# A change to a kernel

A Trainium2 kernel in Tile for eight cores. Each change is traced through the code before it is run; then its result is given, and at the end why.

## The reference

~~~python
import numpy as np
import jax
import jax.numpy as jnp
def _softmax(x, axis=-1):
    return jax.nn.softmax(x, axis=axis)
def _gelu(x):
    return jax.nn.gelu(x, approximate=True)
def _silu(x):
    return jax.nn.silu(x)
def _sigmoid(x):
    return jax.nn.sigmoid(x)
def _layernorm(x, axis=-1, eps=1e-05):
    m = jnp.mean(x, axis=axis, keepdims=True)
    v = jnp.var(x, axis=axis, keepdims=True)
    return (x - m) / jnp.sqrt(v + eps)
def _scatter_add(tgt, idx, src, axis=0):
    return tgt.at[idx].add(src)
def _segment_sum(src, seg, n):
    return jax.ops.segment_sum(src, seg, n)
kernel_name = 'mk_adaln_ffn_d1_seqx_r8_a5725b'
def setup_float32(seed: int=0):
    np.random.seed(seed)
    _w = jnp.asarray
    def _rec_inputs():
        import jax
        import jax.numpy as jnp
        _rk = jax.random.key(0)
        x = -0.000125 + 0.9999 * jax.random.normal(jax.random.fold_in(_rk, 1), (32, 128, 128), jnp.float32)
        _lenS = 128 - jax.random.randint(jax.random.fold_in(_rk, 7), (32,), 0, max(1, 128 // 4) + 1, jnp.int32)
        _lenS2 = 128 - jax.random.randint(jax.random.fold_in(_rk, 8), (32,), 0, max(1, 128 // 4) + 1, jnp.int32)
        cond_1024 = -0.00493535 + 1.00056 * jax.random.normal(jax.random.fold_in(_rk, 11), (32, 128), jnp.float32)
        return (x, cond_1024)
    x, cond_1024 = _rec_inputs()
    def _L0_cond_setup():
        import jax, jax.numpy as jnp
        import numpy as np
        import math
        N, T, D, H = (64, 64, 128, 128)
        key = jax.random.key(0)
        k1, k2, k3, k4 = jax.random.split(key, 4)
        x = jax.random.normal(k1, (N, T, D), dtype=jnp.float32)
        h0 = jax.random.normal(k2, (N, H), dtype=jnp.float32)
        Wx = jax.random.normal(k3, (D, 4 * H), dtype=jnp.float32) / math.sqrt(D)
        Wh = jax.random.normal(k4, (H, 4 * H), dtype=jnp.float32) / math.sqrt(H)
        b = jnp.zeros((4 * H,), dtype=jnp.float32)
        return {'x': x, 'h0': h0, 'Wx': Wx, 'Wh': Wh, 'b': b}
    _L0_cond_all = _L0_cond_setup()
    _L0_cond_in = {k: v for k, v in _L0_cond_all.items() if k in ('Wx', 'Wh', 'b')}
    del _L0_cond_all
    def _L0_ffn_setup():
        import jax, jax.numpy as jnp
        import numpy as np
        D, H, O, E, TOPK = (128, 512, 128, 8, 2)
        B, S = (4, 128)
        key = jax.random.key(0)
        ks = jax.random.split(key, 12)
        std = 0.02
        return {'hidden_states': jax.random.normal(ks[0], (B, S, D), dtype=jnp.float32), 'norm_weight': jnp.ones((D,), dtype=jnp.float32), 'router_w': jax.random.normal(ks[1], (E, D), dtype=jnp.float32) * std, 'sw1': jax.random.normal(ks[2], (D, H), dtype=jnp.float32) * (1.0 / np.sqrt(D)), 'sb1': jnp.zeros((H,), dtype=jnp.float32), 'sw2': jax.random.normal(ks[3], (H, O), dtype=jnp.float32) * (1.0 / np.sqrt(H)), 'sb2': jnp.zeros((O,), dtype=jnp.float32), 'ew1': jax.random.normal(ks[4], (E, D, H), dtype=jnp.float32) * (1.0 / np.sqrt(D)), 'eb1': jnp.zeros((E, H), dtype=jnp.float32), 'ew2': jax.random.normal(ks[5], (E, H, O), dtype=jnp.float32) * (1.0 / np.sqrt(H)), 'eb2': jnp.zeros((E, O), dtype=jnp.float32)}
    _L0_ffn_all = _L0_ffn_setup()
    _L0_ffn_in = {k: v for k, v in _L0_ffn_all.items() if k in ('norm_weight', 'router_w', 'sw1', 'sb1', 'sw2', 'sb2', 'ew1', 'eb1', 'ew2', 'eb2')}
    del _L0_ffn_all
    return {'x': x, 'cond_1024': cond_1024, 'L0_cond_Wx': _L0_cond_in['Wx'], 'L0_cond_Wh': _L0_cond_in['Wh'], 'L0_cond_b': _L0_cond_in['b'], 'L0_ffn_norm_weight': _L0_ffn_in['norm_weight'], 'L0_ffn_router_w': _L0_ffn_in['router_w'], 'L0_ffn_sw1': _L0_ffn_in['sw1'], 'L0_ffn_sb1': _L0_ffn_in['sb1'], 'L0_ffn_sw2': _L0_ffn_in['sw2'], 'L0_ffn_sb2': _L0_ffn_in['sb2'], 'L0_ffn_ew1': _L0_ffn_in['ew1'], 'L0_ffn_eb1': _L0_ffn_in['eb1'], 'L0_ffn_ew2': _L0_ffn_in['ew2'], 'L0_ffn_eb2': _L0_ffn_in['eb2']}
def reference_float32(x, cond_1024, L0_cond_Wx, L0_cond_Wh, L0_cond_b, L0_ffn_norm_weight, L0_ffn_router_w, L0_ffn_sw1, L0_ffn_sb1, L0_ffn_sw2, L0_ffn_sb2, L0_ffn_ew1, L0_ffn_eb1, L0_ffn_ew2, L0_ffn_eb2):
    import jax
    import jax.numpy as jnp
    def _L0_cond_ref(x, h0, Wx, Wh, b):
        import jax, jax.numpy as jnp
        import numpy as np
        import math
        N, T, D, H = (64, 64, 128, 128)
        Hdim = h0.shape[1]
        c0 = jnp.zeros_like(h0)
        xW = jnp.einsum('ntd,dk->tnk', x, Wx) + b
        def step(carry, xw_t):
            prev_h, prev_c = carry
            a = xw_t + prev_h @ Wh
            i = jax.nn.sigmoid(a[:, :Hdim])
            f = jax.nn.sigmoid(a[:, Hdim:2 * Hdim])
            o = jax.nn.sigmoid(a[:, 2 * Hdim:3 * Hdim])
            g = jnp.tanh(a[:, 3 * Hdim:])
            next_c = f * prev_c + i * g
            next_h = o * jnp.tanh(next_c)
            return ((next_h, next_c), next_h)
        _, hs = jax.lax.scan(step, (h0, c0), xW)
        return jnp.transpose(hs, (1, 0, 2))
    def _L0_ffn_ref(hidden_states, norm_weight, router_w, sw1, sb1, sw2, sb2, ew1, eb1, ew2, eb2):
        import jax, jax.numpy as jnp
        import numpy as np
        D, H, O, E, TOPK = (128, 512, 128, 8, 2)
        B, S = (4, 128)
        b, s, d = hidden_states.shape
        var = jnp.mean(jnp.square(hidden_states), axis=-1, keepdims=True)
        normed = hidden_states * jax.lax.rsqrt(var + 1e-08) * norm_weight
        shared = jnp.maximum(normed @ sw1 + sb1, 0.0) @ sw2 + sb2
        flat = normed.reshape(-1, d)
        T = flat.shape[0]
        probs = jax.nn.sigmoid(flat @ router_w.T)
        scores, idx = jax.lax.top_k(probs, TOPK)
        w = scores / (jnp.sum(scores, axis=-1, keepdims=True) + 1e-06)
        comb = jnp.zeros((T, E), dtype=flat.dtype)
        comb = comb.at[jnp.arange(T)[:, None], idx].add(w)
        h = jnp.maximum(jnp.einsum('td,edh->teh', flat, ew1) + eb1[None, :, :], 0.0)
        eo = jnp.einsum('teh,eho->teo', h, ew2) + eb2[None, :, :]
        routed = jnp.einsum('teo,te->to', eo, comb)
        return shared + routed.reshape(b, s, -1)
    x = x + _L0_ffn_ref(_L0_cond_ref(x, cond_1024, L0_cond_Wx, L0_cond_Wh, L0_cond_b), L0_ffn_norm_weight, L0_ffn_router_w, L0_ffn_sw1, L0_ffn_sb1, L0_ffn_sw2, L0_ffn_sb2, L0_ffn_ew1, L0_ffn_eb1, L0_ffn_ew2, L0_ffn_eb2)
    return x
_drawn_inputs = setup_float32
def setup_float32(seed=0):
    import zlib
    import numpy as np
    out = dict(_drawn_inputs(seed))
    spreads = {'L0_cond_b': (0.0, 0.1),
     'L0_ffn_norm_weight': (1.0, 0.2),
     'L0_ffn_sb1': (0.0, 0.1),
     'L0_ffn_sb2': (0.0, 0.1),
     'L0_ffn_eb1': (0.0, 0.1),
     'L0_ffn_eb2': (0.0, 0.1)}
    factors = {}
    for name, (base, spread) in spreads.items():
        noise = np.random.default_rng([zlib.crc32(name.encode()), seed]).standard_normal(out[name].shape)
        drawn = base * np.exp(spread * noise) if base else spread * noise
        out[name] = jnp.asarray(drawn.astype(out[name].dtype))
    for name, factor in factors.items():
        out[name] = (out[name] * factor).astype(out[name].dtype)
    return out
def setup_inputs():
    return {k: jnp.asarray(v).astype(jnp.bfloat16) for k, v in setup_float32(0).items()}
def reference(**inputs):
    out = reference_float32(**{k: v.astype(jnp.float32) for k, v in inputs.items()})
    return jax.tree.map(lambda v: v.astype(jnp.bfloat16), out)
~~~

## The kernel

This version passes the check below.

~~~python
import numpy as np
import ml_dtypes
import concourse.bass as bass
from concourse import mybir
from concourse.kernels.custom_comms.mesh import tile_mesh_allgather_device
ACT = mybir.ActivationFunctionType
ALU = mybir.AluOpType
F32, BF16, F16, I32 = mybir.dt.float32, mybir.dt.bfloat16, mybir.dt.float16, mybir.dt.int32
B, T = 4, 128
W, L, S = 24, 4, 26
GROUPS = [(0, 9), (9, 9), (18, 8)]
N = W + L
TP = W + L * S
TOL = 2.0 ** -8
E, H, D, C = 8, 512, 128, 4
def input_shard_spec():
    cores = ("core_a", "core_b", "hbm")
    return {"x": (cores, None, None), "cond_1024": (cores, None)}
def kernel(tc, ins, outs):
    nc = tc.nc
    x, out = ins["x"], outs[0]
    pe, act, dve, pool, sp = nc.tensor, nc.scalar, nc.vector, nc.gpsimd, nc.sync
    with tc.sbuf_pool(name="const", bufs=1) as cp, \
            tc.sbuf_pool(name="work", bufs=3) as wp, \
            tc.sbuf_pool(name="h1p", bufs=3) as hp:
        act.preload_act_table_set("sigmoid_and_others")
        xN = cp.tile([128, B, D], BF16, name="xN")
        sp.dma_start(out=xN[:], in_=x[:, :, :].rearrange("b t d -> t b d"))
        ident_d = nc.inline_tensor(np.eye(128, dtype=ml_dtypes.bfloat16), name="ident")
        ident = cp.tile([128, 128], BF16, name="identity")
        sp.dma_start(out=ident[:], in_=ident_d[:, :])
        wx = cp.tile([128, 512], BF16, name="wx")
        act.dma_start(out=wx[:], in_=ins["L0_cond_Wx"][:, :])
        wh = cp.tile([128, 512], BF16, name="wh")
        act.dma_start(out=wh[:], in_=ins["L0_cond_Wh"][:, :])
        RM = max(n for _, n in GROUPS) * B
        KB = 512 // (4 * RM)
        selv = np.zeros((4, 4, KB * RM), np.float32)
        selv[0, 0] = 0.5
        selv[1, 1] = 0.5
        selv[2, 3] = 0.5
        selv[3, 2] = 1.0
        sel_d = nc.inline_tensor(selv.reshape(4, -1).astype(ml_dtypes.bfloat16), name="sel")
        sel = cp.tile([128, 4, KB, RM], BF16, name="sel_t")
        brow = cp.tile([128, 128], BF16, name="brow")
        pool.memset(sel[:], 0.0)
        pool.memset(brow[:], 0.0)
        sp.dma_start(out=sel[0:4].rearrange("p g k r -> p (g k r)"), in_=sel_d[:, :])
        sp.dma_start(out=brow[0:4, :], in_=ins["L0_cond_b"][:].rearrange("(g d) -> g d", g=4))
        cond = cp.tile([B, D], BF16, name="cond")
        act.dma_start(out=cond[:], in_=ins["cond_1024"][:, :])
        w1 = cp.tile([128, E + 1, H], BF16, name="w1")
        sp.dma_start(out=w1[:, 0:E, :], in_=ins["L0_ffn_ew1"][:, :, :].rearrange("e d h -> d e h"))
        sp.dma_start(out=w1[:, E, :], in_=ins["L0_ffn_sw1"][:, :])
        w2 = cp.tile([128, E + 1, C, D], BF16, name="w2")
        sp.dma_start(out=w2[:, 0:E], in_=ins["L0_ffn_ew2"][:, :, :].rearrange("e (p c) o -> p e c o", c=C))
        sp.dma_start(out=w2[:, E], in_=ins["L0_ffn_sw2"][:, :].rearrange("(p c) o -> p c o", c=C))
        b1b = cp.tile([128, E + 1, C], BF16, name="b1b")
        sp.dma_start(out=b1b[:, 0:E], in_=ins["L0_ffn_eb1"][:, :].rearrange("e (p c) -> p e c", c=C))
        sp.dma_start(out=b1b[:, E], in_=ins["L0_ffn_sb1"][:].rearrange("(p c) -> p c", c=C))
        b2 = cp.tile([E + 1, D], BF16, name="b2")
        sp.dma_start(out=b2[0:E, :], in_=ins["L0_ffn_eb2"][:, :])
        sp.dma_start(out=b2[E:E + 1, :], in_=ins["L0_ffn_sb2"][:].rearrange("(a o) -> a o", a=1))
        rw = cp.tile([E, D], BF16, name="rw")
        sp.dma_start(out=rw[:], in_=ins["L0_ffn_router_w"][:, :])
        nwb = cp.tile([128, 1], BF16, name="nwb")
        sp.dma_start(out=nwb[:], in_=ins["L0_ffn_norm_weight"][:].rearrange("(p a) -> p a", a=1))
        wxs = cp.tile([128, 512], BF16, name="wxs")
        dve.tensor_scalar(wxs[:, 0:384], wx[:, 0:384], 0.5, None, ALU.mult)
        dve.tensor_copy(wxs[:, 384:512], wx[:, 384:512])
        whs = cp.tile([128, 512], BF16, name="whs")
        dve.tensor_scalar(whs[:, 0:384], wh[:, 0:384], 0.25, None, ALU.mult)
        dve.tensor_scalar(whs[:, 384:512], wh[:, 384:512], 0.5, None, ALU.mult)
        gcol = [slice(0, 128), slice(128, 256), slice(384, 512), slice(256, 384)]
        xT = cp.tile([128, B, TP], BF16, name="xT")
        if TP > T:
            pool.memset(xT[:, :, T:TP], 0.0)
        hnat, hsave, csave, cfin = [], [], [], []
        for g, (s0, n) in enumerate(GROUPS):
            hnat.append(cp.tile([128, B, L * (n - 1) + N], F16, name=f"hnat{g}"))
            hsave.append(cp.tile([128, B, n], F16, name=f"hsave{g}"))
            csave.append(cp.tile([128, B, n], F32, name=f"csave{g}"))
        def cell(bank4, hrhs, c_in, out_h, tag, R, shape):
            for g in range(4):
                pe.matmul(bank4(g, g + 1), whs[:, gcol[g]], hrhs, start=False, stop=True, skip_group_check=True)
            nst = wp.tile([128, 4, R], F32, name=f"st{tag}")
            act.activation(c_in[:, 0:3, :], bank4(0, 3), ACT.Tanh)
            og = wp.tile([128, R], F32, name=f"og{tag}")
            act.activation(og[:], bank4(3, 4), ACT.Tanh)
            pr = wp.tile([128, 2, R], F32, name=f"pr{tag}")
            dve.scalar_tensor_tensor(pr[:], c_in[:, 0:2, :], 1.0, c_in[:, 2:4, :], ALU.add, ALU.mult)
            dve.scalar_tensor_tensor(nst[:, 3, :], pr[:, 1, :], 0.5, pr[:, 0, :], ALU.mult, ALU.add)
            tcell = wp.tile([128, R], F32, name=f"tc{tag}")
            act.activation(tcell[:], nst[:, 3, :], ACT.Tanh, scale=0.5)
            dve.scalar_tensor_tensor(out_h, shape(og[:]), 1.0, shape(tcell[:]), ALU.add, ALU.mult)
            return nst
        with tc.psum_pool(name="px", bufs=1) as px, tc.psum_pool(name="pg", bufs=2) as pg:
            xps = px.tile([128, B, T], BF16, name="xps", tag="m")
            for b in range(B):
                pe.transpose(xps[:, b, :], xN[:, b, :], ident[:])
            dve.tensor_copy(xT[:, :, 0:T], xps[:])
            cps = px.tile([128, B], BF16, name="cps", tag="m")
            pe.transpose(cps[:], cond[:], ident[0:B, 0:B])
            h0 = cp.tile([128, B], F16, name="h0")
            dve.tensor_scalar(h0[:], cps[:], 2.0, None, ALU.mult)
            rps = px.tile([128, E], BF16, name="rps", tag="m")
            pe.transpose(rps[:], rw[:], ident[0:E, 0:E])
            rT = cp.tile([128, E], BF16, name="rT")
            dve.tensor_copy(rT[:], rps[:])
            banks = {}
            blocks = [(k0, min(KB, N - k0)) for k0 in range(0, N, KB)]
            def xpart(g, i):
                s0, n = GROUPS[g]
                R = n * B
                k0, m = blocks[i]
                bank = pg.tile([128, 4, KB, R], F32, name=f"bank{g}")
                banks[g, i] = bank
                pe.matmul(bank[:], brow[:], sel[:, :, :, 0:R], start=True, stop=False, skip_group_check=True)
                base = xT[:, 0:B, L * s0 + k0:L * s0 + k0 + m]
                rhs = bass.AP(base.tensor, base.offset, [base.ap[0], [1, m], [TP, B], [L, n]])
                for q in range(4):
                    pe.matmul(bank[:, q, 0:m, :], wxs[:, gcol[q]], rhs, start=False, stop=False,
                              skip_group_check=True)
            sts, hprev = [], []
            for g, (s0, n) in enumerate(GROUPS):
                st = wp.tile([128, 4, n * B], F32, name=f"st{g}")
                dve.memset(st[:, 3, :], 0.0)
                sts.append(st)
                hz = cp.tile([128, B, n], F16, name=f"hz{g}")
                pool.memset(hz[:], 0.0)
                if g == 0:
                    dve.tensor_copy(hz[:, :, 0], h0[:])
                hprev.append(hz[:])
                xpart(g, 0)
            for g in range(len(GROUPS)):
                xpart(g, 1)
            for i, (k0, m) in enumerate(blocks):
                for kk in range(m):
                    k = k0 + kk
                    for g, (s0, n) in enumerate(GROUPS):
                        bank = banks[g, i]
                        hv = hnat[g][:, :, k:k + L * (n - 1) + 1:L]
                        sts[g] = cell(lambda a, z: (bank[:, a, kk, :] if z == a + 1 else bank[:, a:z, kk, :]),
                                      hprev[g], sts[g], hv, g, n * B,
                                      lambda a: a.rearrange("p (b s) -> p b s", b=B))
                        hprev[g] = hv
                        if k == W - 1:
                            pool.tensor_copy(hsave[g][:], hv)
                            pool.tensor_copy(csave[g][:], sts[g][:, 3, :].rearrange("p (b s) -> p b s", b=B))
                if i + 2 < len(blocks):
                    for g in range(len(GROUPS)):
                        xpart(g, i + 2)
            for g, (s0, n) in enumerate(GROUPS):
                cfin.append(sts[g][:, 3, :].rearrange("p (b s) -> p b s", b=B))
        b1 = cp.tile([128, E + 1, C], F32, name="b1")
        pool.tensor_copy(b1[:], b1b[:])
        nws = cp.tile([128, 1], F32, name="nws")
        pool.tensor_scalar(nws[:], nwb[:], float(np.sqrt(128.0)), None, ALU.mult)
        ones = cp.tile([128, 128], BF16, name="ones")
        pool.memset(ones[:], 1.0)
        mhalf = cp.tile([128, 4], F32, name="mhalf")
        pool.memset(mhalf[:], -0.5)
        res = cp.tile([128, B, D], BF16, name="res")
        def ffn(pieces, tag, pz, po, pm):
            sq = cp.tile([128, B, T], BF16, name=f"sq{tag}")
            for lo, hi, src in pieces:
                dve.tensor_tensor(sq[:, :, lo:hi], src, src, ALU.mult)
            sps = pm.tile([128, 4], F32, name="sps", tag="m")
            for j in range(4):
                pe.matmul(sps[:, j:j + 1], sq[:, j, :], ones[:, 0:1], start=True, stop=True)
            ssum = cp.tile([128, 4], F32, name=f"ssum{tag}")
            dve.tensor_scalar(ssum[:], sps[:], 128 * 4e-8, None, ALU.add)
            rtok = cp.tile([128, 4], F32, name=f"rtok{tag}")
            pool.tensor_tensor(rtok[:], ssum[:], mhalf[:], ALU.pow)
            rtok16 = cp.tile([128, 4], F16, name=f"rtok16{tag}")
            pool.tensor_copy(rtok16[:], rtok[:])
            rs = pm.tile([128, B, T], F32, name="rs", tag="m")
            for j in range(4):
                pe.matmul(rs[:, j, :], rtok16[:, j:j + 1].broadcast_to([128, 128]), ident[:],
                          start=True, stop=True)
            hn = cp.tile([128, B, T], F16, name=f"hn{tag}")
            for lo, hi, src in pieces:
                dve.scalar_tensor_tensor(hn[:, :, lo:hi], src, nws[:], rs[:, :, lo:hi], ALU.mult, ALU.mult)
            hnf = hn[:].rearrange("p b t -> p (b t)")
            lps = pm.tile([128, 4, E], F32, name="lps", tag="m")
            for j in range(4):
                pe.matmul(lps[:, j, :], hn[:, j, :], rT[:], start=True, stop=True)
            prob = cp.tile([128, 4, E], F32, name=f"prob{tag}")
            act.activation(prob[:], lps[:], ACT.Sigmoid)
            m8 = cp.tile([128, 4, 8], F32, name=f"m8{tag}")
            for j in range(4):
                dve.max(m8[:, j, :], prob[:, j, :])
            den = cp.tile([128, 4], F32, name=f"den{tag}")
            dve.scalar_tensor_tensor(den[:], m8[:, :, 0], 1e-6, m8[:, :, 1], ALU.add, ALU.add)
            rden = cp.tile([128, 4], F32, name=f"rden{tag}")
            dve.reciprocal(rden[:], den[:])
            dve.memset(m8[:, :, 2:8], -1.0)
            rest = cp.tile([128, 4, E], F32, name=f"rest{tag}")
            for j in range(4):
                dve.match_replace(rest[:, j, :], m8[:, j, :], prob[:, j, :], 0.0)
            comb = cp.tile([128, 4, E], F32, name=f"comb{tag}")
            dve.tensor_tensor(comb[:], prob[:], rest[:], ALU.subtract)
            dve.tensor_tensor(comb[:], comb[:], rden[:].unsqueeze(2).broadcast_to([128, 4, E]), ALU.mult)
            comb9 = cp.tile([128, 4, E + 1], BF16, name=f"comb9{tag}")
            dve.memset(comb9[:, :, E:E + 1], 1.0)
            dve.tensor_copy(comb9[:, :, 0:E], comb[:])
            cT = pm.tile([E + 1, 512], BF16, name="cT", tag="m")
            for j in range(4):
                pe.transpose(cT[:, 128 * j:128 * j + 128], comb9[:, j, :], ident[:])
            combT = cp.tile([E + 1, 512], BF16, name=f"combT{tag}")
            dve.tensor_copy(combT[:], cT[:])
            acc = cp.tile([128, 4, D], F32, name=f"acc{tag}")
            for e in range(E + 1):
                h1 = hp.tile([128, C, 512], BF16, name="h1")
                for c in range(C):
                    z = pz.tile([128, 512], F32, name="z")
                    pe.matmul(z[:], w1[:, e, c::C], hnf, start=True, stop=True)
                    if c != 3:
                        act.activation(h1[:, c, :], z[:], ACT.Relu, bias=b1[:, e, c:c + 1])
                    else:
                        dve.tensor_scalar(h1[:, c, :], z[:], b1[:, e, c:c + 1], 0.0, ALU.add, ALU.max)
                o = po.tile([128, 4, D], F32, name="o")
                for j in range(4):
                    cols = slice(128 * j, 128 * j + 128)
                    if e == E:
                        pe.matmul(o[:, j, :], combT[:, cols], b2[:], start=True, stop=False)
                    for c in range(C):
                        pe.matmul(o[:, j, :], h1[:, c, cols], w2[:, e, c, :], start=(c == 0 and e != E),
                                  stop=(c == C - 1))
                if e == E:
                    dve.tensor_tensor(res[:], o[:], acc[:], ALU.add)
                else:
                    for j in range(4):
                        dve.scalar_tensor_tensor(acc[:, j, :], o[:, j, :], comb[:, j, e:e + 1],
                                                 xN[:, j, :] if e == 0 else acc[:, j, :], ALU.mult, ALU.add)
        pieces = []
        for g, (s0, n) in enumerate(GROUPS):
            lo = 0 if g == 0 else L * s0 + W
            hi = min(T, L * (s0 + n) + W)
            pieces.append((lo, hi, hnat[g][:, :, lo - L * s0:hi - L * s0]))
        with tc.psum_pool(name="pz", bufs=4) as pz, tc.psum_pool(name="po", bufs=2) as po, \
                tc.psum_pool(name="pm", bufs=2) as pm:
            NB = S - 1
            diff = cp.tile([128, 2, B, NB], F32, name="diff")
            for g, (s0, n) in enumerate(GROUPS):
                lo = W - 1 + L
                hf = hnat[g][:, :, lo:lo + L * (n - 1) + 1:L]
                nxt = [(s0, n - 1, hsave[g][:, :, 1:n], csave[g][:, :, 1:n], 0)]
                if g + 1 < len(GROUPS):
                    nxt.append((s0 + n - 1, 1, hsave[g + 1][:, :, 0:1], csave[g + 1][:, :, 0:1], n - 1))
                for d0, m, hs, cs, o0 in nxt:
                    pool.tensor_tensor(diff[:, 0, :, d0:d0 + m], hf[:, :, o0:o0 + m], hs, ALU.subtract)
                    pool.tensor_tensor(diff[:, 1, :, d0:d0 + m], cfin[g][:, :, o0:o0 + m], cs, ALU.subtract)
            dfl = diff[:].rearrange("p a b s -> p (a b s)")
            good = cp.tile([128, 2 * B * NB], BF16, name="good")
            pool.tensor_tensor(dfl, dfl, dfl, ALU.mult)
            pool.tensor_scalar(good[:], dfl, TOL * TOL, None, ALU.is_le)
            cnt = pm.tile([1, 2 * B * NB], F32, name="cnt", tag="m")
            pe.matmul(cnt[:], ones[:, 0:1], good[:], start=True, stop=True)
            tot = cp.tile([1, 1], F32, name="tot")
            dve.reduce_sum(tot[:], cnt[:], axis=mybir.AxisListType.X)
            flag = cp.tile([1, 1], I32, name="flag")
            dve.tensor_scalar(flag[:], tot[:], float(128 * 2 * B * NB) - 0.5, None, ALU.is_lt)
            ffn(pieces, "", pz, po, pm)
            _, (bad,) = nc.values_load_multi_w_load_instructions(flag[0:1, 0:1], min_val=0, max_val=1)
            with tc.If(bad > 0):
                hseq = cp.tile([128, T, B], F16, name="hseq")
                hst = cp.tile([128, B], F16, name="hst")
                cst = cp.tile([128, 4, B], F32, name="cst")
                dve.tensor_copy(hst[:], h0[:])
                dve.memset(cst[:, 3, :], 0.0)
                with tc.For_i(0, T, 1) as t:
                    bk = pm.tile([128, 4, B], F32, name="bk", tag="m")
                    pe.matmul(bk[:], brow[:], sel[:, :, 0, 0:B], start=True, stop=False, skip_group_check=True)
                    for q in range(4):
                        pe.matmul(bk[:, q, :], wxs[:, gcol[q]], xT[:, :, bass.ds(t, 1)], start=False, stop=False,
                                  skip_group_check=True)
                    nst = cell(lambda a, z: (bk[:, a, :] if z == a + 1 else bk[:, a:z, :]),
                               hst[:], cst, hst[:], "f", B, lambda a: a)
                    dve.tensor_copy(cst[:, 3, :], nst[:, 3, :])
                    pool.tensor_copy(hseq[:, bass.ds(t, 1), :].rearrange("p a b -> p (a b)"), hst[:])
                ffn([(0, T, hseq[:].rearrange("p t b -> p b t"))], "f", pz, po, pm)
        every = cp.tile([128, 8, B, D], BF16, name="every")
        tile_mesh_allgather_device(tc, every[:].rearrange("p r j d -> p r (j d)"),
                                   res[:].rearrange("p j d -> p (j d)"), "R p f -> S p R f",
                                   replica_groups=[list(range(8))])
        o4 = out[:, :, :].rearrange("g t d -> t g d")
        ev = every[:].rearrange("p r j d -> p (r j) d")
        for q, eng in enumerate((sp, act)):
            eng.dma_start(out=o4[:, 16 * q:16 * q + 16], in_=ev[:, 16 * q:16 * q + 16])
~~~

## The check

Each version is built for the chip and then run in the instruction-level simulator with its race detector on. The run must end, and the outputs must be finite and agree with the reference within bounds. A version can fail by a data race, a semaphore race, a deadlock, NaN or inf, wrong values, a read of memory that it has not written, or a refusal by the build. The simulator fills memory that was never written with NaN and refuses most reads of bytes that still belong to an earlier tile. Tile gives a tile its slot at its first write; tiles of one tag take their slots in the order in which the code first writes them, while other ready work may be reordered; a deadlock over slots is found when the kernel is built. The race detector takes semaphore waits and drains, with what follows from them, as order. Queue order serves between TensorE's matmuls and transposes, except in the row-tile case below; on another engine it does not order a compute instruction's write after an earlier compute instruction's read, whatever the distance. It also counts as data races, when nothing orders them, two engines on one PSUM bank and 32-partition quadrant, reads included; two matmuls from different row tiles of one tiling mode into one bank and quadrant; and two Pool instructions in which different Q7 cores both read or both write the same 16 partitions, the cores being counted from each operand's start partition. A wait on an engine's compute instruction covers its earlier compute instructions. Most reads of SBUF or PSUM bytes last written under another tensor's name are refused, padding included.

## Change 1, to the kernel above

~~~diff
--- before.py
+++ after.py
@@ -110,17 +110,22 @@
             banks = {}
             blocks = [(k0, min(KB, N - k0)) for k0 in range(0, N, KB)]
             def xpart(g, i):
+                if i >= len(blocks):
+                    return []
                 s0, n = GROUPS[g]
                 R = n * B
                 k0, m = blocks[i]
                 bank = pg.tile([128, 4, KB, R], F32, name=f"bank{g}")
                 banks[g, i] = bank
-                pe.matmul(bank[:], brow[:], sel[:, :, :, 0:R], start=True, stop=False, skip_group_check=True)
                 base = xT[:, 0:B, L * s0 + k0:L * s0 + k0 + m]
                 rhs = bass.AP(base.tensor, base.offset, [base.ap[0], [1, m], [TP, B], [L, n]])
-                for q in range(4):
-                    pe.matmul(bank[:, q, 0:m, :], wxs[:, gcol[q]], rhs, start=False, stop=False,
+                def xm(q):
+                    pe.matmul(bank[:, q, 0:m, :], wxs[:, gcol[q]], rhs, start=True, stop=False,
                               skip_group_check=True)
+                def bm(q):
+                    pe.matmul(bank[:, q, 0:m, :], brow[:], sel[:, q, 0:m, 0:R], start=False, stop=False,
+                              skip_group_check=True)
+                return [(f, q) for q in range(4) for f in (xm, bm)]
             sts, hprev = [], []
             for g, (s0, n) in enumerate(GROUPS):
                 st = wp.tile([128, 4, n * B], F32, name=f"st{g}")
@@ -131,10 +136,10 @@
                 if g == 0:
                     dve.tensor_copy(hz[:, :, 0], h0[:])
                 hprev.append(hz[:])
-                xpart(g, 0)
-            for g in range(len(GROUPS)):
-                xpart(g, 1)
+                for f, q in xpart(g, 0):
+                    f(q)
             for i, (k0, m) in enumerate(blocks):
+                todo = [xpart(g, i + 1) for g in range(len(GROUPS))]
                 for kk in range(m):
                     k = k0 + kk
                     for g, (s0, n) in enumerate(GROUPS):
@@ -144,12 +149,12 @@
                                       hprev[g], sts[g], hv, g, n * B,
                                       lambda a: a.rearrange("p (b s) -> p b s", b=B))
                         hprev[g] = hv
+                        td = todo[g]
+                        for f, q in td[len(td) * kk // m:len(td) * (kk + 1) // m]:
+                            f(q)
                         if k == W - 1:
                             pool.tensor_copy(hsave[g][:], hv)
                             pool.tensor_copy(csave[g][:], sts[g][:, 3, :].rearrange("p (b s) -> p b s", b=B))
-                if i + 2 < len(blocks):
-                    for g in range(len(GROUPS)):
-                        xpart(g, i + 2)
             for g, (s0, n) in enumerate(GROUPS):
                 cfin.append(sts[g][:, 3, :].rearrange("p (b s) -> p b s", b=B))
         b1 = cp.tile([128, E + 1, C], F32, name="b1")
~~~

### Trace

1. The diff, hunk by hunk.
 - `xpart` returns `[]` when `i >= len(blocks)`.
 - The matmul `pe.matmul(bank[:], brow[:], sel[:, :, :, 0:R], start=True, ...)` that covered the whole bank is removed.
 - `xm(q)` writes `bank[:, q, 0:m, :]` from `wxs` and `rhs`, now with `start=True`.
 - `bm(q)` adds the bias to the same columns from `brow` and `sel[:, q, 0:m, 0:R]`, with `start=False`.
 - `xpart` returns eight callables, ordered xm0, bm0, xm1, bm1, up to bm3.
 - Block 0 runs all eight at once. Block i+1's are spread over block i's steps, after each group's `cell`.
 - The two-block lookahead is removed.

2. Sizes. RM = 9*4 = 36 and KB = 512 // 144 = 3. A bank tile holds 4*3*36 = 432 fp32 for groups 0 and 1, and 384 for group 2, so each fits one 2 KiB bank. The names bank0, bank1 and bank2 with `bufs=2` take six banks, and `px` takes one with tag "m". That makes seven of eight, unchanged. N = 28 gives ten blocks: k0 = 0, 3, ..., 27, the last with m = 1.

3. Do the spread slices issue every callable before use? With m = 3 and eight entries the slices are 0:2, 2:5 and 5:8. During block 0, kk = 0 issues xm0 and bm0, kk = 1 issues xm1, bm1 and xm2, and kk = 2 issues the rest. For i = 8 the same slices fill block 9 completely. For i = 9 `xpart(g, 10)` is empty. `bank`, `m`, `R` and `rhs` are locals of each `xpart` call, so the closures hold their own values. `len(td) * (kk + 1) // m` ends at 8, which closes this.

4. Can the slots deadlock? Block i+1 of group g is first written during block i and takes the slot of block i-1, whose last `act.activation` comes earlier in the code. Blocks i and i+1 occupy two slots. First writes go block by block within each tag, so no instruction waits on a later one.

5. Are the operands legal and written? In `bm`, `sel[:, q, 0:m, 0:R]` has m*R columns per partition, which matches the output. `sel` and `brow` are zeroed over all 128 partitions, then rows 0 to 3 are loaded. In block 9 only kk = 0 is written, and `cell` reads only `bank[:, a, kk, :]` and `bank[:, a:z, kk, :]` with kk = 0. The columns left unwritten are never read.

6. Does a bank collision appear? The new matmuls for block i+1 go to a different bank from the one ACT is reading for block i. Reuse of the block i-1 slot is ordered behind its readers by the tile release. No new pair of engines shares a bank.

7. What do the written-bits hold after one `xpart`? The Trainium skill's PSUM page states that a matmul with `first_mm` clears the bits of the whole 2 KiB bank on each quadrant it writes, leaving the data. One without it adds where the bit is set and overwrites where it is clear. In code order for block 0, group 0:
 - xm0 clears the bank and sets the 108 columns of q = 0. bm0 adds the bias there correctly.
 - xm1 clears the bank, including q = 0, and sets q = 1. bm1 adds correctly.
 - xm2 and bm2 do the same for q = 2, clearing q = 0 and q = 1.
 - xm3 clears q = 0, 1 and 2 and sets q = 3. bm3 adds.
 At the end the data of all four gates is x part plus bias, but only q = 3 has its bits set.

8. What does the recurrent matmul then do? `cell` issues `pe.matmul(bank4(g, g + 1), whs[:, gcol[g]], hrhs, start=False, ...)`. At kk = 0, the bits for q = 0, 1 and 2 are clear, so `h @ Wh` replaces the x part and the bias. Only q = 3 adds. At kk = 1 and kk = 2 the columns are different and still clear, so the same loss occurs. By `gcol`, q = 0, 1, 2 are gates i, f and g, and q = 3 is o. The removed whole-bank matmul was the only one with `start=True` and left every bit set. Moving the later callables between cells of the previous block does not help, since all eight precede the cells that use their bank.

9. Could the fallback hide this? The branch `with tc.If(bad > 0)` recomputes with `bk`, whose single `start=True` matmul covers all of `bk[:]` before `start=False` accumulation. That path is still right, so it must be decided whether `flag` becomes 1. It does so only if a segment's state at k = 27 differs from the next segment's saved state at k = 23 by more than 2**-8.

10. Run the damaged recurrence. Every segment except segment 0 starts from `hz` = 0 and a zero cell state. With i, f and g fed only by `h @ Wh`, the first step gives Tanh(0) = 0 for all three. `pr[:, 0]` = (0 + 1)*0 and `pr[:, 1]` = (0 + 1)*0, so the new cell is 0 and h = (og + 1)*0 = 0. This repeats for all 28 steps. Comparisons among segments 1 to 25 are 0 against 0 and pass exactly.

11. Segment 0 starts from h0, so its state is compared with segment 1's zero. Near zero, c' is about 0.5 c + 0.5 h Wh with h about 0.5 c. Wh is normal over sqrt(128), of spectral radius about 1, so the factor per step is at most about 0.75 to 0.8. Over 28 steps that is around 1e-3 or less for the slowest mode, and a typical element of the doubled state is about 1e-4. This lies below 0.0039. It is an estimate, but all eight cores would have to exceed the tolerance for the fallback to restore the whole output. `flag` is expected to stay 0.

12. What reaches `res`? For t >= 28 every hidden state is zero. `ssum` is 128*4e-8 = 5.12e-6, its power -0.5 is about 442, which F16 holds, and `hn` is 0. Every `prob` is 0.5 and `den` about 1, so nothing divides by zero. The result there is x plus bias terms of the feed-forward part, finite and without the true LSTM contribution. The real normalized input has unit scale, so errors are of order one. Earlier tokens also lack the x part of three gates.

13. Weighing. The cleared bits of q = 0, 1 and 2 are certain on the written order and raise no error by themselves. The self-check accepts the damaged states because they agree with each other. No build refusal, race, hang or NaN was found ahead of that. The forecast is finite output that disagrees with the reference.

Verdict before the run: it gives wrong values (chance of passing: 4 in 100).

### Result

The version gave wrong values.

~~~text
AssertionError: relative error 6.816950e-01 > 2e-2
assert 0.6816950131498587 < 0.02
~~~

## Trying a fix

Step 7 finds it: `xm` passes `start=True` for every q, so only q = 3 keeps its bits, and `cell` overwrites the other gates. The relative error 6.816950e-01 against 2e-2 is that loss. The repair needs one clear per bank, at its first matmul, xm0.

~~~diff
--- before.py
+++ after.py
@@ -121,5 +121,5 @@
                 rhs = bass.AP(base.tensor, base.offset, [base.ap[0], [1, m], [TP, B], [L, n]])
                 def xm(q):
-                    pe.matmul(bank[:, q, 0:m, :], wxs[:, gcol[q]], rhs, start=True, stop=False,
+                    pe.matmul(bank[:, q, 0:m, :], wxs[:, gcol[q]], rhs, start=(q == 0), stop=False,
                               skip_group_check=True)
                 def bm(q):
~~~

xm0 clears the whole bank's bits; xm1 to xm3 then overwrite their own clear columns, and every `bm` and recurrent matmul adds. Bank count and slot order stay as traced. The new reliance is that xm0 runs before the other gates' matmuls on disjoint columns. It is first in code, and queue order serves between TensorE's matmuls into one bank of one tile. Refusal of an unflagged first write is a small risk. Chance of passing: 88 in 100.

The patched version passed the check.

The pass confirms one clear per bank, at xm0, with the spreading and the one-block lookahead kept. It cures the fault and gives up no part of the change. xm0 and the later gates' matmuls write disjoint columns, so xm0's lead rests on TensorE's queue keeping the order of the code; the run met no refusal of the unflagged first writes. The patched version was not run on a chip.

## Why change 1 failed

The deciding rule is on the Trainium skill's PSUM page: a matmul with `first_mm` clears the written-bits of its whole 2 KiB bank on each quadrant written, not only those of its own columns. Before the change, one matmul over `bank[:]` did the clearing and set the bits of all four gates, and none after it in that bank carried `start=True`. A chip would be wrong too: the page measured this rule on trn2, with no error raised.

The trace in hindsight. The forecast was right. Step 7 decided it by following the bits through xm0 to bm3, and step 8 carried them into `cell`; both hold. Step 11 rested on an estimate of the decay and said so. The failure shows that the fallback did not restore the output, though no run prints the flag of any core. The patched version keeps the bank and slot plan of the change, and its pass agrees with steps 3 to 6.

To carry over. When one whole-bank `start=True` matmul is split into per-region ones, replay the written-bits of the bank in issue order up to the last accumulating matmul; only the first one into that bank and quadrant may carry `start=True` while other regions already written there still await accumulation.
